# Graph attention layer followed by a gated mixture-of-experts feed-forward block

A Trainium2 kernel in raw Bass, and a series of changes to it. Each change is traced through the code, then its result is given.

The kernel runs `attention_block` and then `ffn_block`, each as one instruction stream per engine, ordered by counting semaphores. The feed-forward part has `NS` steps, one per tile and expert: a loop over slots `u` runs the first expert layer `Z1` = 4 steps ahead and the second `Z2` = 2 steps ahead of the output layer, `y_layer`. For that layer VectorE forms differences of half-row blocks in `g2`, ScalarE and VectorE split them into `h2_hi` and `h2_lo`, each with two slots, and TensorE accumulates seven block products over the eight experts in four banks of `m_ps`. `t4_ready`, `h2_hi_ready`, `h2_lo_ready` and `step_done` carry each step from engine to engine. At the last step the split runs in two pieces, `y_layer` follows `LAST_ORDER` with `product_done` counts, and VectorE combines the products under `last_ready`.

## The inputs

The reference program's inputs, by name, type and shape:

~~~text
x: float32 [16, 1024, 256]
adj: int32 [16, 1024, 1024]
L0_gnn_W: float32 [256, 256]
L0_gnn_a: float32 [512]
L0_ffn_Wr: float32 [256, 8]
L0_ffn_br: float32 [8]
L0_ffn_W1: float32 [8, 256, 256]
L0_ffn_b1: float32 [8, 256]
L0_ffn_g1: float32 [8, 256]
L0_ffn_be1: float32 [8, 256]
L0_ffn_m1: float32 [8, 256]
L0_ffn_v1: float32 [8, 256]
L0_ffn_W2: float32 [8, 256, 256]
L0_ffn_b2: float32 [8, 256]
L0_ffn_g2: float32 [8, 256]
L0_ffn_be2: float32 [8, 256]
L0_ffn_m2: float32 [8, 256]
L0_ffn_v2: float32 [8, 256]
L0_ffn_Wo: float32 [8, 256, 256]
L0_ffn_bo: float32 [8, 256]
~~~

## The kernel

This version passes the check below. Parts that the changes do not touch are left out, as marked.

~~~python
from contextlib import ExitStack
import concourse.bass as bass
import concourse.mybir as mybir
FP32 = mybir.dt.float32
FP32R = mybir.dt.float32r
INT32 = mybir.dt.int32
ALU = mybir.AluOpType
ACT = mybir.ActivationFunctionType
AX = mybir.AxisListType
P = 128
BANK = 512
LN_EPS = 1e-5
BN_EPS = 1e-3
SLOPE = 0.2
EDGE_UNIT = 2.0 ** -64
TINY = 1e-30
DMA = 16
def wait(eng, sem, value):
    if isinstance(value, int) and value <= 0:
        return
    eng.wait_ge(sem, value)
def bits(ap):
    return ap.bitcast(FP32)
def split_matmul(pe, out, w_hi, w_lo, x_hi, x_lo, first, last):
    pe.matmul(out, w_hi, x_hi, start=first, stop=False)
    pe.matmul(out, w_hi, x_lo, start=False, stop=False)
    return pe.matmul(out, w_lo, x_hi, start=False, stop=last)
class TileNorm:
    def __init__(self, keep, sem, minus_half, ln_eps, CT, D):
        self.CT, self.minus_half, self.ln_eps = CT, minus_half, ln_eps
        self.xn = keep("ffn_xn", [P, CT, D])
        self.stats, self.mv = keep("ffn_stats", [P, CT, 6]), keep("ffn_mv", [P, CT, 2])
        self.vareps, self.rstd = keep("ffn_vareps", [P, CT]), keep("ffn_rstd", [P, CT])
        self.stat, self.mv_ready, self.vareps_ready = sem("ffn_stat"), sem("ffn_mv_ready"), sem("ffn_vareps_ready")
        self.rstd_ready, self.xn_ready = sem("ffn_rstd_ready"), sem("ffn_xn_ready")
    def statistics(self, dve, x1, x1_in, turn, rows=None):
        dve.wait_ge(x1_in, DMA * turn)
        for s in range(self.CT) if rows is None else rows:
            dve.bn_stats(self.stats[:, s, :], x1[:, s, :]).then_inc(self.stat, 1)
    def mean_var(self, dve, n, waited):
        if not waited:
            dve.wait_ge(self.stat, self.CT * n)
        for s in range(self.CT):
            last = dve.bn_aggr(self.mv[:, s, :], self.stats[:, s, :])
        last.then_inc(self.mv_ready, 1)
    def deviation(self, pool, n):
        pool.wait_ge(self.mv_ready, n)
        pool.tensor_tensor(self.vareps[:, :], self.mv[:, :, 1], self.ln_eps[:, :], ALU.add) \
            .then_inc(self.vareps_ready, 1)
        pool.wait_ge(self.vareps_ready, n)
        pool.tensor_tensor(self.rstd[:, :], self.vareps[:, :], self.minus_half[:, :], ALU.pow) \
            .then_inc(self.rstd_ready, 1)
    def normalise(self, dve, x1, n):
        dve.wait_ge(self.rstd_ready, n)
        for s in range(self.CT):
            last = dve.tensor_scalar(self.xn[:, s, :], x1[:, s, :], self.mv[:, s, 0:1], self.rstd[:, s:s + 1],
                                     ALU.subtract, ALU.mult)
        last.then_inc(self.xn_ready, 1)
def program(nc, x, adj, W, a, Wr, br, W1, b1, g1, be1, m1, v1, W2, b2, g2, be2, m2, v2, Wo, bo, out):
    B, N, D = x.shape
    E = Wr.shape[1]
    KB = D // P
    TB = N // P
    CT = BANK // P
    CH = N // BANK
    assert B % 2 == 0 and D == 2 * P and CH == 2 and E == 8 and TB == 8
    x1_dram = nc.dram_tensor("x1_scratch", [CH, B, P, CT, D], FP32, kind="Internal").ap()
    w_dram = nc.dram_tensor("w_scratch", [E, CH, BANK], FP32, kind="Internal").ap()
    wo_dram = nc.dram_tensor("wo_scratch", [E, P, 2, 7, P], FP32, kind="Internal").ap()
    persistent = ExitStack()
    with persistent:
        def keep(name, shape, dt=FP32):
            return persistent.enter_context(nc.sbuf_tensor(name, shape, dt))
# ... lines 74 to 83 left out
        def keep_sem(name):
            return persistent.enter_context(nc.semaphore(name))
# ... lines 86 to 92 left out
def attention_block(nc, x, adj, W, a, W1, W2, x1_dram, ident, minus_half, ln_eps, w12_hi, w12_lo, feat_sum,
                    small_dram, small_sb, norm, ffn_x1, ffn_x1_in):
    B, N, D = x.shape
    E = W1.shape[0]
    KB, TB, CT = D // P, N // P, BANK // P
    PAIRS = B // 2
    UT = 2 * TB
    DX = D + 2
    HEADS = TB // 2
    Wr, br, bo, bn1, bn2 = small_dram
    wr_sb, br_sb, bo_sb, bn_scale, bn_shift = small_sb
    EK = E * KB
    NORM_SLOT = UT - 7
    EP = E // PAIRS
    TASKS = 2 * EP
    TASK_SLOTS = UT // TASKS
    assert E % PAIRS == 0 and UT % TASKS == 0
    ctx = ExitStack()
    with ctx:
        def sb(name, shape, dt=FP32):
            return ctx.enter_context(nc.sbuf_tensor(name, shape, dt))
        def ps(name, shape, dt=FP32):
            return ctx.enter_context(nc.psum_tensor(name, shape, dt))
        def sem(name):
            return ctx.enter_context(nc.semaphore(name))
# ... lines 118 to 164 left out
        S = {n: sem(n) for n in names}
        def tile_at(k, u, off, last):
            t = u + off
            ok = (t >= 0 or not isinstance(k, int)) and (t < UT or not last)
            return ok, t, k * UT + (t + 1)
        def head_at(k, u, last, ahead=3):
            g = u + ahead
            if g < 0:
                return None
            off = g // TB + 1
            return None if last and off >= 2 else (off, g % TB)
        def stats_at(k, u, last):
            found = head_at(k, u, last, 4)
            return found if found and found[1] < HEADS else None
        def task_at(k, i):
            return i // EP, k * EP + i % EP
        def first_head(j):
            return (pT_ps[j // 2][:, (j % 2) * 2 * KB:(j % 2 + 1) * 2 * KB, :].rearrange("p t c -> p (t c)"),
                    upper[j // 2][:, (j % 2) * BANK:(j % 2 + 1) * BANK].rearrange("p (k c) -> p k c", k=KB),
                    (head_ps, attn_ps)[j % 2])
        def later_head(j):
            return head_ps[:, 0, :], hT[:, :, :], head_ps
        def parity(t):
            return (t // TB) % 2
        block = ctx.enter_context(nc.Block())
        @block.sync
        def _(sp):
# ... lines 192 to 195 left out
            def load_x(b, i, j):
                h = slice(2 * j, 2 * j + 2)
                sp.dma_start(x_sb[i][:, h, :], x[b].rearrange("(t p) d -> p t d", p=P)[:, h, :]) \
                    .then_inc(x_in[i][j], DMA)
            def load_adj(b, it, i):
                sp.dma_start(adj_sb[i][:, :], adj[b, it * P:(it + 1) * P, :]).then_inc(adj_in[i], DMA)
# ... lines 202 to 215 left out
            def load_weights(k, i):
                layer, e = task_at(k, i)
                sp.dma_start(w_stage[i % 2][:, :].rearrange("p (k d) -> p k d", k=KB),
                             (W1, W2)[layer][e].rearrange("(k p) d -> p k d", p=P)).then_inc(stage_in[i % 2], DMA)
            def slot(k, u, last):
                ok, t, n = tile_at(k, u, 1, last)
                if ok:
                    wait(sp, S["x1_ready"], n)
                    it = t % TB
                    sp.dma_start(x1_dram[it // CT, 2 * k + t // TB, :, it % CT, :],
# ... lines 226 to 229 left out
                if ok:
                    wait(sp, S["masked_ready"], n - 2)
                    load_adj(2 * k + t // TB, t % TB, t % 2)
                if u >= 0 and u % TASK_SLOTS == TASK_SLOTS // 2:
                    i = u // TASK_SLOTS + 1
                    if i < TASKS or not last:
                        wait(sp, S["w12_lo_ready"], k * TASKS + (i - 1))
                        load_weights(k + i // TASKS, i % TASKS)
                if last and u == NORM_SLOT - 1:
# ... lines 239 to 254 left out
        def _(pool):
# ... lines 256 to 269 left out
            def head_rstd(c, i):
                pool.wait_ge(S["xs_mv_ready"], c)
                pool.tensor_tensor(xs_vareps[:, i, :], xs_mv[:, i, :, 1], ln_eps[:, 0:2], ALU.add) \
                    .then_inc(S["xs_vareps_ready"], 1)
                pool.wait_ge(S["xs_vareps_ready"], c)
                pool.tensor_tensor(xs_rstd[:, i, :], xs_vareps[:, i, :], minus_half[:, 0:2], ALU.pow) \
                    .then_inc(S["xs_rstd_ready"], 1)
            def split_weights_lo(k, i):
                layer, e = task_at(k, i)
                pool.wait_ge(S["w12_hi_ready"], k * TASKS + (i + 1))
                pool.tensor_tensor(w12_lo[:, layer, e, :], w_stage[i % 2][:, :], bits(w12_hi[:, layer, e, :]),
                                   ALU.subtract).then_inc(S["w12_lo_ready"], 1)
            def slot(k, u, last):
                ok, t, n = tile_at(k, u, 2, last)
# ... lines 284 to 334 left out
        def _(pe):
# ... lines 336 to 345 left out
            def head_transpose(b, j, i, turn, first=False):
                xT, _, _ = (first_head if first else later_head)(j)
                if j == 0:
                    wait(pe, S["ej_rows_ready"], b)
                elif not first:
                    pe.wait_ge(S["wh_lo_ready"], b * TB + 2 * j)
# ... lines 352 to 369 left out
            def spread_ej(b, i):
                pe.wait_ge(S["wh_lo_ready"], b * TB + TB)
                for t in range(TB):
                    at = (t % CT) * P
                    last = pe.transpose(head_ps[:, t // CT, at:at + P],
                                        e_cols[i][:, t ^ 1, 1:2].to_broadcast([P, P]), ident[:, :])
                    if t % CT == CT - 1:
                        last.then_inc(S["ej_rows_psum"], 1)
            def slot(k, u, last_pair):
# ... lines 379 to 382 left out
                if ok:
                    pe.wait_ge(S["probs_ready"], n)
                    wait(pe, S["pT_lo_ready"], n - 2)
                    for j in range(TB):
                        last = pe.transpose(pT_ps[t % 2][:, j, :], scores[t % 4][:, j * P:(j + 1) * P], ident[:, :])
# ... lines 388 to 391 left out
                if ok:
                    pe.wait_ge(S["pT_lo_ready"], n)
                    wait(pe, S["x1_ready"], n - 2)
                    i, acc = parity(t), attn_ps[:, t % 2, 0:D]
                    for j in range(TB):
# ... lines 397 to 422 left out
        def _(act):
            act.wait_ge(S["wT_ready"], 1)
            act.activation(wx[:, :, :], head_ps[:, :, 0:DX], ACT.Copy).then_inc(S["wx_ready"], 1)
            def head_hT(b, j, first=False):
                xT, hT_j, _ = (first_head if first else later_head)(j)
                act.wait_ge(S["hT_psum"], b * HEADS + (j + 1))
                act.activation(hT_j.rearrange("p k c -> p (k c)"), xT, ACT.Copy) \
                    .then_inc(S["hT_ready"], 1)
            def head_wh(b, j, i, first=False):
                _, _, acc = (first_head if first else later_head)(j)
                act.wait_ge(S["xs_rstd_ready"], b * HEADS + (j + 1))
                for c in range(2):
                    t = 2 * j + c
                    act.wait_ge(S["wh_ready"], b * TB + (t + 1))
                    act.activation(wh_hi[i][:, t, :], acc[:, 1 - c, 0:D], ACT.Copy,
                                   scale=xs_rstd[:, j, 1 - c:2 - c]).then_inc(S["wh_hi_ready"], 1)
            def head_ej(b, i):
                for h in range(2):
                    act.wait_ge(S["ej_rows_psum"], 2 * b + (h + 1))
                    last = act.activation(ej_rows[i][:, h * BANK:(h + 1) * BANK], head_ps[:, h, :], ACT.Copy,
                                          scale=-EDGE_UNIT)
                last.then_inc(S["ej_rows_ready"], 1)
            def split_weights_hi(k, i):
                layer, e = task_at(k, i)
                act.wait_ge(stage_in[i % 2], DMA * (k * EP + (i // 2 + 1)))
                act.activation(w12_hi[:, layer, e, :], w_stage[i % 2][:, :], ACT.Copy).then_inc(S["w12_hi_ready"], 1)
            def relu(k, u, last):
                ok, t, n = tile_at(k, u, 5, last)
                if ok:
                    act.wait_ge(S["masked_ready"], n)
                    wait(act, S["lrelu_ready"], n - 2)
                    act.activation(upper[t % 2][:, :], scores[t % 4][:, :], ACT.Relu, scale=1.0 - 1.0 / SLOPE,
                                   bias=e_cols[parity(t)][:, (t % TB) ^ 1, 0:1]).then_inc(S["upper_ready"], 1)
            def upper_half(k, u, last):
                ok, t, n = tile_at(k, u, 3, last)
                if ok:
                    act.wait_ge(S["pT_ready"], n)
                    wait(act, S["attn_ready"], n - 2)
                    act.activation(pT_hi[t % 2][:, :, :], pT_ps[t % 2][:, :, :], ACT.Copy) \
                        .then_inc(S["pT_hi_ready"], 1)
            def slot(k, u, last):
# ... lines 464 to 483 left out
                if ok:
                    act.wait_ge(S["lrelu_ready"], n)
                    act.activation(neg_max[:, c], row_max[:, c], ACT.Copy, scale=-1.0).then_inc(S["negmax_ready"], 1)
                if post:
                    act.wait_ge(S["x1_negmean_ready"], pn)
# ... lines 489 to 512 left out
        def _(dve):
# ... lines 514 to 525 left out
            def head_stats(b, j, i, turn):
                dve.wait_ge(x_in[i][j], DMA * turn)
                for c in range(2):
                    dve.bn_stats(xs_stats[:, j, c, :], x_sb[i][:, 2 * j + c, :]).then_inc(S["xs_stat"], 1)
            def head_mean_var(b, j, waited):
                if not waited:
                    dve.wait_ge(S["xs_stat"], 2 * (b * HEADS + (j + 1)))
                for c in range(2):
                    last = dve.bn_aggr(xs_mv[:, j, 1 - c, :], xs_stats[:, j, c, :])
                last.then_inc(S["xs_mv_ready"], 1)
            def head_wh(b, j, i, first=False):
                _, _, acc = (first_head if first else later_head)(j)
                for c in range(2):
# ... lines 539 to 543 left out
                    dve.scalar_tensor_tensor(wh_lo[i][:, t, :], acc[:, 1 - c, 0:D], rstd, bits(wh_hi[i][:, t, :]),
                                             ALU.mult, ALU.subtract).then_inc(S["wh_lo_ready"], 1)
            def slot(k, u, last):
                head = head_at(k, u, last)
# ... lines 548 to 578 left out
                if ok:
                    dve.wait_ge(adj_in[t % 2], DMA * (k * (UT // 2) + (t // 2 + 1)))
                    if t % TB == 0:
                        dve.wait_ge(S["ej_rows_ready"], 2 * k + (t // TB + 1))
                    wait(dve, S["pT_ready"], n - 4)
                    dve.scalar_tensor_tensor(scores[t % 4][:, :], adj_sb[t % 2][:, :], 0.0, ej_rows[parity(t)][:, :],
                                             ALU.is_equal, ALU.add).then_inc(S["masked_ready"], 1)
                ok, t, n = tile_at(k, u, 3, last)
                if ok:
                    if stats:
                        dve.wait_ge(S["xs_stat"], 2 * ((2 * k + stats[0]) * HEADS + stats[1] + 1))
                    dve.wait_ge(S["pT_hi_ready"], n)
                    wait(dve, S["attn_ready"], n - 2)
                    dve.tensor_tensor(pT_lo[t % 2][:, :, :], pT_ps[t % 2][:, :, :], bits(pT_hi[t % 2][:, :, :]),
                                      ALU.subtract).then_inc(S["pT_lo_ready"], 1)
                if stats:
                    head_mean_var(2 * k + stats[0], stats[1], ok)
# ... lines 596 to 603 left out
            def invert_sum(c, n):
                dve.wait_ge(S["den_ready"], n)
                dve.reciprocal(row_inv[:, c:c + 1], row_den[:, c:c + 1]).then_inc(S["inv_ready"], 1)
# ... lines 607 to 627 left out
            BIAS, GAMMA, BETA, MEAN, VAR = range(5)
# ... lines 629 to 645 left out
                slot(PAIRS - 1, u, True)
def ffn_block(nc, B, Wo, x1_dram, w_dram, wo_dram, out, ident, minus_half, node_table, w12_hi, w12_lo,
              wr_sb, br_sb, bo_sb, bn_scale, bn_shift, norm, x1_first, x1_first_in):
    TB, D = node_table.shape[1], node_table.shape[2]
    E, KB = wr_sb.shape[2], D // P
    CT, CH = BANK // P, TB * P // BANK
    TILES = B * CH
    NS = TILES * E
    HALF = BANK // 2
    Z1, Z2 = 4, 2
    XB = 4
    assert B >= 3 and KB == 2 and CT == 4 and CH == 2
    B12, B11, B22, B21, T1, T3, T2, T4 = range(8)
    A21, A11, A22, A12, S1, S3, S2, S4 = range(8)
    P1, P6, P2, P7, P5, P4, P3 = range(7)
    U3, U4, C22, C21, C12 = range(5)
    PRODUCTS = ((P1, A11, B11), (P2, A12, B21), (P5, S1, T1), (P7, S3, T3), (P6, S2, T2), (P3, S4, B22), (P4, A22, T4))
    OPENERS = (P1, P2, P5, P3)
    LAST_ORDER = (0, 1, 5, 4, 3, 6, 2)
    ctx = ExitStack()
    with ctx:
        def sb(name, shape, dt=FP32):
            return ctx.enter_context(nc.sbuf_tensor(name, shape, dt))
        def ps(name, banks):
            return ctx.enter_context(nc.psum_tensor(name, [P, banks, BANK], FP32))
        def sem(name):
            return ctx.enter_context(nc.semaphore(name))
        gate = [sb(f"gate_row{i}", [P, BANK]) for i in range(2)]
        wo_ops = [sb(f"wo_ops{i}", [P, 2, 7, P], FP32R) for i in range(2)]
        logits, expd, w_sb = (sb(f"gate_{n}", [P, TB, E]) for n in ("logits", "expd", "w"))
        top, total, inv = (sb(f"gate_{n}", [P, TB]) for n in ("top", "total", "inv"))
        x1_sb = [x1_first] + [sb(f"ffn_x1{i}", [P, CT, D]) for i in range(1, XB)]
        half_shift, shift = sb("ffn_half_shift", [P, CT]), sb("ffn_shift", [P, CT])
        xT_hi = [sb(f"xT_hi{i}", [P, KB, BANK], FP32R) for i in range(2)]
        xT_lo = [sb(f"xT_lo{i}", [P, KB, BANK], FP32R) for i in range(2)]
        h1 = sb("h1", [P, KB, BANK])
        h1_hi = [sb(f"h1_hi{i}", [P, KB, BANK], FP32R) for i in range(2)]
        h1_lo = [sb(f"h1_lo{i}", [P, KB, BANK], FP32R) for i in range(2)]
        h2 = sb("h2", [P, KB, BANK])
        g2 = sb("h2_sums", [P, 8, HALF])
        h2_hi = [sb(f"h2_hi{i}", [P, 7, HALF], FP32R) for i in range(2)]
        h2_lo = [sb(f"h2_lo{i}", [P, 7, HALF], FP32R) for i in range(2)]
# ... lines 688 to 698 left out
        def m_at(q):
            return m_ps[:, q // 2, (q % 2) * HALF:(q % 2 + 1) * HALF]
# ... lines 701 to 711 left out
        S = {n: sem(f"ffn_{n}") for n in names}
        COMBINES = 4
        def is_step(s):
            return 0 <= s < NS
        def sums_home(e):
            return ((e - 1) % 3, (e - 1) // 3) if e else (3, 0)
        def tile_due(u, at, ahead):
            t = u // E + ahead
            return t if u % E == at and 0 <= t < TILES else None
        block = ctx.enter_context(nc.Block())
        @block.sync
        def _(sp):
            def load_sums(e):
                i, _ = sums_home(e)
                for m in range(KB):
                    sp.dma_start(wo_sums[i][:, (1 - m):4:2, :],
                                 Wo[e].rearrange("(k p) d -> p k d", p=P)[:, :, m * P:(m + 1) * P]) \
                        .then_inc(sums_in[i], DMA)
            def load_gate(s):
                sp.dma_start(gate[s % 2][:, :], w_dram[s % E, (s // E) % CH].partition_broadcast(P)) \
                    .then_inc(gate_in[s % 2], DMA)
            def load_x1(t):
                sp.dma_start(x1_sb[t % XB][:, :, :], x1_dram[t % CH, t // CH]).then_inc(x1_in[t % XB], DMA)
            def rows_out(t):
                return out[t // CH].rearrange("(c s p) d -> c p s d", c=CH, p=P)[t % CH]
            def slot(u):
                e = u + 1
                if 0 <= e < E:
                    sp.wait_ge(S["wo_lo_ready"], e + 1)
                    sp.dma_start(wo_dram[e], bits(wo_ops[e % 2][:, :, :, :])).then_inc(ops_stored[e % 2], DMA)
                    if 1 <= e < E - 3:
                        load_sums(e + 3)
                s = u + 1
                if E <= s < NS:
                    sp.wait_ge(S["step_done"], s - 1)
                    if s < E + 2:
                        sp.wait_ge(ops_stored[s % 2], DMA * (E // 2))
                    sp.dma_start(bits(wo_ops[s % 2][:, :, :, :]), wo_dram[s % E]).then_inc(ops_in[s % 2], DMA)
                t = tile_due(u, 6, -1)
                if t is not None:
# ... lines 752 to 754 left out
                if t is not None:
                    wait(sp, stored[t % XB], DMA * (t // XB))
                    load_x1(t)
                s = u + Z2 + 2
                if u >= -Z2 and s < NS:
                    sp.wait_ge(S["gated_ready"], s - 1)
                    load_gate(s)
            for e in range(2):
# ... lines 763 to 778 left out
            for i in range(XB):
                sp.wait_ge(stored[i], DMA * (TILES // XB + (1 if i == t % XB else 0)))
            for i in range(2):
                sp.wait_ge(ops_stored[i], DMA * (E // 2))
# ... lines 783 to 794 left out
            def slot(u):
                t = tile_due(u, 4, 2)
                if t is not None:
                    norm.deviation(pool, t + 1)
                    shift_rows(t + 1)
# ... lines 800 to 802 left out
        def _(pe):
            def transpose_x(acc, d):
                for s in range(CT):
                    last = pe.transpose(acc[:, s * P:(s + 1) * P], norm.xn[:, s, d * P:(d + 1) * P], ident[:, :])
                last.then_inc(S["xT_psum"], 1)
            def transpose_y(acc, half):
                blocks = ((comb[:, C12, :], comb[:, C22, :]), (prod[:, P2, :], comb[:, C21, :]))[half]
                for s in range(CT // 2):
                    for d in range(KB):
                        last = pe.transpose(acc[:, s * D + d * P:s * D + (d + 1) * P],
                                            blocks[d][:, s * P:(s + 1) * P], ident[:, :])
                last.then_inc(S["out_psum"], 1)
            def z_layer(layer, e, m, x_hi, x_lo):
                acc = z_ps[:, (z1_bank, z2_bank)[layer][m], :]
                for k in range(KB):
                    at = slice(k * D + m * P, k * D + (m + 1) * P)
                    done = split_matmul(pe, acc, w12_hi[:, layer, e, at], w12_lo[:, layer, e, at], x_hi[:, k, :],
                                        x_lo[:, k, :], k == 0, k == KB - 1)
                done.then_inc(S[("z1_ready", "z2_ready")[layer]], 1)
            def y_layer(e, w, x_hi, x_lo, final):
                for q, a, t in PRODUCTS if not final else [PRODUCTS[i] for i in LAST_ORDER]:
                    if final and t == T2:
                        pe.wait_ge(S["h2_lo_ready"], NS + 1)
                    w_hi, w_lo, x = w[:, 0, a - 1, :], w[:, 1, a - 1, :], t - 1
                    pe.matmul(m_at(q), w_hi, x_hi[:, x, :], start=e == 0 and q in OPENERS, stop=False,
                              skip_group_check=True)
                    pe.matmul(m_at(q), w_hi, x_lo[:, x, :], start=False, stop=False, skip_group_check=True)
                    done = pe.matmul(m_at(q), w_lo, x_hi[:, x, :], start=False, stop=e == E - 1, skip_group_check=True)
                    if final and q != P5:
                        done.then_inc(S["product_done"], 1)
                done.then_inc(S["step_done"], 1)
            def transpose_gate():
                pe.wait_ge(S["w_ready"], 1)
                for it in range(TB):
                    last = pe.transpose(m_ps[0:E, it // CT, (it % CT) * P:(it % CT + 1) * P], w_sb[:, it, :],
                                        ident[:, :])
                last.then_inc(S["wT_psum"], 1)
            def gate_bias():
                pe.wait_ge(S["wT_ready"], 1)
                for it in range(TB):
                    last = pe.matmul(m_ps[:, it // 2, (it % 2) * D:(it % 2 + 1) * D], wT_sb[:, it * P:(it + 1) * P],
                                     bo_sb[:, :], start=True, stop=True)
                last.then_inc(S["table_psum"], 1)
            def slot(u):
                s = u + Z2
                if is_step(s):
                    pe.wait_ge(S["h1_lo_ready"], s + 1)
                    wait(pe, S["relu2_ready"], 2 * s - 1)
                    z_layer(1, s % E, 0, h1_hi[s % 2], h1_lo[s % 2])
                    if is_step(s + 1):
# ... lines 853 to 860 left out
                for d in range(KB):
                    t = tile_due(u, 1 + d, 1)
                    if t is not None and u >= 0:
                        pe.wait_ge(norm.xn_ready, t + 1)
                        if d == 0:
                            wait(pe, S["out_ready"], 2 * (t - 2))
                        else:
                            pe.wait_ge(S["xT_lo_ready"], 2 * t + 1)
                        transpose_x(turn, d)
                for h in range(2):
                    t = tile_due(u, 3 + h, -1)
                    if t is not None:
                        pe.wait_ge(S["comb_ready"], COMBINES * (t + 1))
                        if h == 0:
                            wait(pe, S["xT_lo_ready"], 2 * min(t + 3, TILES))
                        else:
                            pe.wait_ge(S["out_ready"], 2 * t + 1)
                        transpose_y(turn, h)
                s = u
                if is_step(s):
                    pe.wait_ge(S["h2_lo_ready"], s + 1)
                    if s < E:
                        pe.wait_ge(S["wo_lo_ready"], s + 1)
                    else:
                        pe.wait_ge(ops_in[s % 2], DMA * (s // 2 - E // 2 + 1))
                    if s == 0:
                        pe.wait_ge(S["table_ready"], 1)
                    elif s % E == 0:
                        pe.wait_ge(S["prod_ready"], 2 * (s // E))
                    y_layer(s % E, wo_ops[s % 2], h2_hi[s % 2], h2_lo[s % 2], s == NS - 1)
                s = u + Z1
                if is_step(s):
                    i = (s // E) % 2
                    if s % E == 0:
                        pe.wait_ge(S["xT_lo_ready"], 2 * (s // E + 1))
                    wait(pe, S["relu2_ready"], 2 * (s - 1))
                    wait(pe, S["h1_ready"], 2 * (s - 1) + 1)
                    z_layer(0, s % E, 0, xT_hi[i], xT_lo[i])
                    wait(pe, S["h1_ready"], 2 * s)
                    z_layer(0, s % E, 1, xT_hi[i], xT_lo[i])
            transpose_x(turn, 0)
            transpose_x(z_ps[:, 2, :], 1)
            for it in range(TB):
                for d in range(KB):
                    at = (it * KB + d) * P
                    last = pe.transpose(m_ps[:, at // BANK, at % BANK:at % BANK + P],
                                        node_table[:, it, d * P:(d + 1) * P], ident[:, :])
            last.then_inc(S["featT_psum"], 1)
# ... lines 909 to 917 left out
            for i, (h, acc) in enumerate(((1, turn), (0, z_ps[:, 2, :]))):
                pe.wait_ge(S["last_ready"], (5, 8)[i])
                transpose_y(acc, h)
        @block.scalar
        def _(act):
            def upper_x(acc, t, d):
                act.wait_ge(S["xT_psum"], 2 * t + (d + 1))
                act.activation(xT_hi[t % 2][:, d, :], acc, ACT.Copy).then_inc(S["xT_hi_ready"], 1)
            def normalise(t, half):
                act.wait_ge(S["shift_ready"], t)
                wait(act, S["xT_psum"], 2 * t)
                for s in range(half * CT // 2, (half + 1) * CT // 2):
                    last = act.activation(norm.xn[:, s, :], x1_sb[t % XB][:, s, :], ACT.Identity,
                                          bias=shift[:, s:s + 1], scale=norm.rstd[:, s:s + 1])
                if half == 1:
                    last.then_inc(norm.xn_ready, 1)
            def copy_gate():
                act.wait_ge(S["wT_psum"], 1)
                act.activation(wT_sb, m_ps[0:E, 0:2, :].rearrange("e k c -> e (k c)"), ACT.Copy) \
                    .then_inc(S["wT_ready"], 1)
            def copy_gate_bias():
                act.wait_ge(S["table_psum"], 1)
                for i in range(2):
                    last = act.activation(w_bo[:, i * CT:(i + 1) * CT, :].rearrange("p t d -> p (t d)"),
                                          m_ps[:, 2 * i:2 * i + 2, :].rearrange("p k c -> p (k c)"), ACT.Copy)
                last.then_inc(S["table_ready"], 1)
            def bn_relu(dst, src, layer, e, m):
                col = slice(e * KB + m, e * KB + m + 1)
                return act.activation(dst, src, ACT.Relu, bias=bn_shift[layer][:, col], scale=bn_scale[layer][:, col])
            def first_relu(s, m):
                if is_step(s):
                    act.wait_ge(S["z1_ready"], 2 * s + (m + 1))
                    wait(act, S["h1_lo_ready"], s)
                    bn_relu(h1[:, m, :], z_ps[:, z1_bank[m], :], 0, s % E, m).then_inc(S["h1_ready"], 1)
            def second_upper(s):
                if is_step(s):
                    parts = ((0, 3), (3, 7)) if s == NS - 1 else ((0, 7),)
                    for a, b in parts:
                        act.wait_ge(S["gated_ready" if b == 3 else "t4_ready"], s + 1)
                        wait(act, S["step_done"], s - 1)
                        act.activation(h2_hi[s % 2][:, a:b, :], g2[:, 1 + a:1 + b, :], ACT.Copy) \
                            .then_inc(S["h2_hi_ready"], 1)
            def weight_upper(e):
                act.wait_ge(S["wo_sum_ready"], 4 * (e + 1))
                wait(act, S["step_done"], e - 1)
                wait(act, ops_stored[e % 2], DMA * (e // 2))
                act.activation(wo_ops[e % 2][:, 0, :, :], wo_sums[sums_home(e)[0]][:, 1:8, :], ACT.Copy) \
                    .then_inc(S["wo_hi_ready"], 1)
            def slot(u):
                first_relu(u + Z1 - 1, 1)
                s = u + Z2
                if is_step(s):
                    wait(act, S["gated_ready"], s)
                    for m in range(KB):
                        act.wait_ge(S["z2_ready"], 2 * s + (m + 1))
                        bn_relu(h2[:, m, :], z_ps[:, z2_bank[m], :], 1, s % E, m).then_inc(S["relu2_ready"], 1)
                s = u + Z1 - 1
                if is_step(s):
                    act.wait_ge(S["h1_ready"], 2 * (s + 1))
                    wait(act, S["z2_ready"], 2 * (s - 1))
                    act.activation(h1_hi[s % 2][:, :, :], h1[:, :, :], ACT.Copy).then_inc(S["h1_hi_ready"], 1)
                if u == -2:
                    copy_gate()
# ... lines 981 to 986 left out
                if t is not None and u >= 0 and t < TILES - 1:
                    act.wait_ge(S["step_done"], E * (t + 1))
                    wait(act, S["out_psum"], 2 * t)
                    act.activation(prod[:, 0:4, :].rearrange("p q c -> p (q c)"),
                                   m_ps[:, 0:2, :].rearrange("p k c -> p (k c)"), ACT.Copy).then_inc(S["prod_ready"], 1)
                for d in range(KB):
                    t = tile_due(u, 1 + d, 1)
# ... lines 994 to 1016 left out
        def _(dve):
            def lower_x(acc, t, d):
                dve.wait_ge(S["xT_hi_ready"], 2 * t + (d + 1))
                dve.tensor_tensor(xT_lo[t % 2][:, d, :], acc, bits(xT_hi[t % 2][:, d, :]), ALU.subtract) \
                    .then_inc(S["xT_lo_ready"], 1)
            def add_out(acc, t, half):
                rows = x1_sb[t % XB][:, half * CT // 2:(half + 1) * CT // 2, :].rearrange("p s d -> p (s d)")
                dve.tensor_tensor(rows, acc, rows, ALU.add).then_inc(S["out_ready"], 1)
            def residual(t, half):
                dve.wait_ge(norm.xn_ready, t + 1)
                part, at = slice(half * CT // 2, (half + 1) * CT // 2), (t % CH) * CT + half * CT // 2
                rows = x1_sb[t % XB][:, part, :]
                dve.tensor_tensor(rows, rows, w_bo[:, at:at + CT // 2, :], ALU.add)
            def spread(ap):
                return ap.unsqueeze(1).to_broadcast([P, 2, HALF])
            def combine(t, part):
                def put(dst, left, right):
                    dve.tensor_tensor(dst, left, right, ALU.add).then_inc(S["comb_ready"], 1)
# ... lines 1035 to 1043 left out
            def weight_sums(e):
# ... lines 1045 to 1047 left out
                for dst, left, right, op in ((S1, A21, A22, ALU.add), (S3, A21, A11, ALU.subtract),
                                             (S2, S1, A11, ALU.subtract), (S4, A12, S2, ALU.subtract)):
                    if dst == S2:
                        dve.wait_ge(S["wo_sum_ready"], done + 1)
                    if dst == S4:
                        dve.wait_ge(S["wo_sum_ready"], done + 3)
                    dve.tensor_tensor(s[:, dst, :], s[:, left, :], s[:, right, :], op).then_inc(S["wo_sum_ready"], 1)
            def weight_lower(e):
                dve.wait_ge(S["wo_hi_ready"], e + 1)
                dve.tensor_tensor(wo_ops[e % 2][:, 1, :, :], wo_sums[sums_home(e)[0]][:, 1:8, :],
                                  bits(wo_ops[e % 2][:, 0, :, :]), ALU.subtract).then_inc(S["wo_lo_ready"], 1)
            def slot(u):
                if u == -2:
# ... lines 1061 to 1065 left out
                for i in range(2):
                    t = tile_due(u, i, -1)
                    if t is not None:
                        combine(t, i)
                    t = tile_due(u, 2 + i, 1)
                    if t is not None and u >= 0:
                        lower_x(turn, t, i)
                    t = tile_due(u, 4 + i, -1)
                    if t is not None:
                        dve.wait_ge(S["out_psum"], 2 * t + (i + 1))
                        add_out(turn, t, i)
                    t = tile_due(u, 4 + i, 1)
                    if t is not None and u >= 0:
                        residual(t, i)
                for i in range(2):
                    t = tile_due(u, 2 + i, 2)
                    if t is not None:
                        norm.statistics(dve, x1_sb[t % XB], x1_in[t % XB], t // XB + 1, range(2 * i, 2 * i + 2))
                s = u + Z2 - 1
                if is_step(s):
                    for i, (a, b) in enumerate(((0, 3), (3, 7)) if s == NS - 1 else ((0, 7),)):
                        dve.wait_ge(S["h2_hi_ready"], s + 1 + i)
                        dve.wait_ge(S["t4_ready"], s + 1)
                        dve.tensor_tensor(h2_lo[s % 2][:, a:b, :], g2[:, 1 + a:1 + b, :], bits(h2_hi[s % 2][:, a:b, :]),
                                          ALU.subtract).then_inc(S["h2_lo_ready"], 1)
                s = u + Z2
                if is_step(s):
                    dve.wait_ge(gate_in[s % 2], DMA * (s // 2 + 1))
                    dve.wait_ge(S["relu2_ready"], 2 * (s + 1))
                    wait(dve, S["h2_lo_ready"], s)
                    dve.tensor_tensor(h2_rows, h2[:, :, :], gate[s % 2][:, :].unsqueeze(1).to_broadcast([P, KB, BANK]),
                                      ALU.mult).then_inc(S["gated_ready"], 1)
                s = u + Z1 - 1
                if is_step(s):
                    dve.wait_ge(S["h1_hi_ready"], s + 1)
                    dve.tensor_tensor(h1_lo[s % 2][:, :, :], h1[:, :, :], bits(h1_hi[s % 2][:, :, :]), ALU.subtract) \
                        .then_inc(S["h1_lo_ready"], 1)
                s = u + Z2
                if is_step(s):
                    dve.wait_ge(S["gated_ready"], s + 1)
                    dve.tensor_tensor(g2[:, T1:T1 + 2, :], spread(g2[:, B12, :]), g2[:, B11:B11 + 2, :],
                                      ALU.subtract).then_inc(S["t13_ready"], 1)
                    dve.wait_ge(S["t13_ready"], s + 1)
                    dve.tensor_tensor(g2[:, T2, :], g2[:, B22, :], g2[:, T1, :], ALU.subtract) \
                        .then_inc(S["t2_ready"], 1)
                    dve.wait_ge(S["t2_ready"], s + 1)
                    dve.tensor_tensor(g2[:, T4, :], g2[:, B21, :], g2[:, T2, :], ALU.subtract) \
                        .then_inc(S["t4_ready"], 1)
                t = tile_due(u, 4, 2)
                if t is not None:
                    norm.mean_var(dve, t + 1, False)
                t = tile_due(u, E - 1, 0)
                if t is not None and t < TILES - 1:
                    dve.wait_ge(S["step_done"], E * (t + 1))
                    wait(dve, S["out_psum"], 2 * t)
                    dve.tensor_copy(prod[:, P5:P3 + 1, :].rearrange("p q c -> p (q c)"),
                                    m_ps[:, 2:4, :].rearrange("p k c -> p (k c)")[:, 0:3 * HALF]) \
# ... lines 1123 to 1125 left out
            def softmax():
# ... lines 1127 to 1133 left out
                dve.tensor_tensor(logits[:, :, :], expd[:, :, :], top[:, :].unsqueeze(2).to_broadcast([P, TB, E]),
                                  ALU.subtract).then_inc(S["centred_ready"], 1)
                dve.wait_ge(S["exp_ready"], 1)
                dve.tensor_reduce(total[:, :], expd[:, :, :], AX.X, ALU.add).then_inc(S["total_ready"], 1)
# ... lines 1138 to 1140 left out
                dve.tensor_tensor(w_sb[:, :, :], expd[:, :, :], inv[:, :].unsqueeze(2).to_broadcast([P, TB, E]),
                                  ALU.mult).then_inc(S["w_ready"], 1)
            for d, acc in enumerate((turn, z_ps[:, 2, :])):
                lower_x(acc, 0, d)
            norm.statistics(dve, x1_sb[1], x1_in[1], 1)
            for e in range(2):
                weight_sums(e)
            slot(-Z1)
            softmax()
            for u in range(1 - Z1, NS):
                if u == 0:
                    dve.wait_ge(S["table_ready"], 1)
                    for i in range(2):
                        residual(0, i)
                slot(u)
            def last_sum(dst, left, q):
                dve.tensor_tensor(dst, left, m_at(q), ALU.add).then_inc(S["last_ready"], 1)
            t = TILES - 1
            dve.wait_ge(S["out_psum"], 2 * t)
            dve.wait_ge(S["product_done"], 4)
            dve.tensor_copy(prod[:, P1, :], m_at(P1)).then_inc(S["last_ready"], 1)
            dve.wait_ge(S["last_ready"], 1)
            last_sum(prod[:, P6, :], prod[:, P1, :], P6)
            dve.wait_ge(S["product_done"], 5)
            last_sum(prod[:, P2, :], prod[:, P1, :], P2)
            dve.wait_ge(S["last_ready"], 2)
            last_sum(comb[:, U3, :], prod[:, P6, :], P7)
            dve.wait_ge(S["last_ready"], 4)
            dve.wait_ge(S["step_done"], NS)
            last_sum(comb[:, C21, :], comb[:, U3, :], P4)
            last_sum(comb[:, C22, :], comb[:, U3, :], P5)
            last_sum(comb[:, U4, :], prod[:, P6, :], P5)
            dve.wait_ge(S["last_ready"], 7)
            last_sum(comb[:, C12, :], comb[:, U4, :], P3)
            for i, (h, acc) in enumerate(((1, turn), (0, z_ps[:, 2, :]))):
                dve.wait_ge(S["out_psum"], 2 * t + (i + 1))
                add_out(acc, t, h)
def n_par(t):
    return t % 2
INPUTS = ["x", "adj", "L0_gnn_W", "L0_gnn_a", "L0_ffn_Wr", "L0_ffn_br",
          "L0_ffn_W1", "L0_ffn_b1", "L0_ffn_g1", "L0_ffn_be1", "L0_ffn_m1", "L0_ffn_v1",
          "L0_ffn_W2", "L0_ffn_b2", "L0_ffn_g2", "L0_ffn_be2", "L0_ffn_m2", "L0_ffn_v2", "L0_ffn_Wo", "L0_ffn_bo"]
def kernel(**inputs):
    import numpy as np
    import concourse.bacc as bacc
    from concourse.bass_utils import run_bass_kernel_spmd
    nc = bacc.Bacc("TRN2", target_bir_lowering=False, num_devices=1)
    arrays, args = {}, []
    for name in INPUTS:
        array = np.ascontiguousarray(inputs[name])
        arrays[f"in_{name}"] = array
        args.append(nc.dram_tensor(f"in_{name}", array.shape, mybir.dt.from_np(array.dtype), kind="ExternalInput").ap())
    args.append(nc.dram_tensor("out", arrays["in_x"].shape, FP32, kind="ExternalOutput").ap())
# ... lines 1194 to 1197 left out
~~~

## The check

Each version is built for the chip and then run in the instruction-level simulator with its race detector on. The run must end, and the outputs must be finite and agree with the reference within bounds. A version can fail by a data race (a PSUM bank conflict among them), a semaphore race, a deadlock, NaN or inf, wrong values, a read of memory that it has not written, or a refusal by the build. The simulator fills memory that was never written with NaN and refuses most reads of bytes that still belong to an earlier tile.

## Change 1, to the kernel above

~~~diff
--- before.py
+++ after.py
@@ -661,7 +661,6 @@
     U3, U4, C22, C21, C12 = range(5)
     PRODUCTS = ((P1, A11, B11), (P2, A12, B21), (P5, S1, T1), (P7, S3, T3), (P6, S2, T2), (P3, S4, B22), (P4, A22, T4))
     OPENERS = (P1, P2, P5, P3)
-    LAST_ORDER = (0, 1, 5, 4, 3, 6, 2)
     ctx = ExitStack()
     with ctx:
         def sb(name, shape, dt=FP32):
@@ -819,17 +818,13 @@
                     done = split_matmul(pe, acc, w12_hi[:, layer, e, at], w12_lo[:, layer, e, at], x_hi[:, k, :],
                                         x_lo[:, k, :], k == 0, k == KB - 1)
                 done.then_inc(S[("z1_ready", "z2_ready")[layer]], 1)
-            def y_layer(e, w, x_hi, x_lo, final):
-                for q, a, t in PRODUCTS if not final else [PRODUCTS[i] for i in LAST_ORDER]:
-                    if final and t == T2:
-                        pe.wait_ge(S["h2_lo_ready"], NS + 1)
+            def y_layer(e, w, x_hi, x_lo):
+                for q, a, t in PRODUCTS:
                     w_hi, w_lo, x = w[:, 0, a - 1, :], w[:, 1, a - 1, :], t - 1
                     pe.matmul(m_at(q), w_hi, x_hi[:, x, :], start=e == 0 and q in OPENERS, stop=False,
                               skip_group_check=True)
                     pe.matmul(m_at(q), w_hi, x_lo[:, x, :], start=False, stop=False, skip_group_check=True)
                     done = pe.matmul(m_at(q), w_lo, x_hi[:, x, :], start=False, stop=e == E - 1, skip_group_check=True)
-                    if final and q != P5:
-                        done.then_inc(S["product_done"], 1)
                 done.then_inc(S["step_done"], 1)
             def transpose_gate():
                 pe.wait_ge(S["w_ready"], 1)
@@ -887,7 +882,7 @@
                         pe.wait_ge(S["table_ready"], 1)
                     elif s % E == 0:
                         pe.wait_ge(S["prod_ready"], 2 * (s // E))
-                    y_layer(s % E, wo_ops[s % 2], h2_hi[s % 2], h2_lo[s % 2], s == NS - 1)
+                    y_layer(s % E, wo_ops[s % 2], h2_hi[s % 2], h2_lo[s % 2])
                 s = u + Z1
                 if is_step(s):
                     i = (s // E) % 2
@@ -951,12 +946,9 @@
                     bn_relu(h1[:, m, :], z_ps[:, z1_bank[m], :], 0, s % E, m).then_inc(S["h1_ready"], 1)
             def second_upper(s):
                 if is_step(s):
-                    parts = ((0, 3), (3, 7)) if s == NS - 1 else ((0, 7),)
-                    for a, b in parts:
-                        act.wait_ge(S["gated_ready" if b == 3 else "t4_ready"], s + 1)
-                        wait(act, S["step_done"], s - 1)
-                        act.activation(h2_hi[s % 2][:, a:b, :], g2[:, 1 + a:1 + b, :], ACT.Copy) \
-                            .then_inc(S["h2_hi_ready"], 1)
+                    act.wait_ge(S["t4_ready"], s + 1)
+                    wait(act, S["step_done"], s - 1)
+                    act.activation(h2_hi[s % 2][:, :, :], g2[:, 1:8, :], ACT.Copy).then_inc(S["h2_hi_ready"], 1)
             def weight_upper(e):
                 act.wait_ge(S["wo_sum_ready"], 4 * (e + 1))
                 wait(act, S["step_done"], e - 1)
@@ -1083,11 +1075,10 @@
                         norm.statistics(dve, x1_sb[t % XB], x1_in[t % XB], t // XB + 1, range(2 * i, 2 * i + 2))
                 s = u + Z2 - 1
                 if is_step(s):
-                    for i, (a, b) in enumerate(((0, 3), (3, 7)) if s == NS - 1 else ((0, 7),)):
-                        dve.wait_ge(S["h2_hi_ready"], s + 1 + i)
-                        dve.wait_ge(S["t4_ready"], s + 1)
-                        dve.tensor_tensor(h2_lo[s % 2][:, a:b, :], g2[:, 1 + a:1 + b, :], bits(h2_hi[s % 2][:, a:b, :]),
-                                          ALU.subtract).then_inc(S["h2_lo_ready"], 1)
+                    dve.wait_ge(S["h2_hi_ready"], s + 1)
+                    dve.wait_ge(S["t4_ready"], s + 1)
+                    dve.tensor_tensor(h2_lo[s % 2][:, :, :], g2[:, 1:8, :], bits(h2_hi[s % 2][:, :, :]), ALU.subtract) \
+                        .then_inc(S["h2_lo_ready"], 1)
                 s = u + Z2
                 if is_step(s):
                     dve.wait_ge(gate_in[s % 2], DMA * (s // 2 + 1))
@@ -1156,17 +1147,15 @@
             def last_sum(dst, left, q):
                 dve.tensor_tensor(dst, left, m_at(q), ALU.add).then_inc(S["last_ready"], 1)
             t = TILES - 1
+            dve.wait_ge(S["step_done"], NS)
             dve.wait_ge(S["out_psum"], 2 * t)
-            dve.wait_ge(S["product_done"], 4)
             dve.tensor_copy(prod[:, P1, :], m_at(P1)).then_inc(S["last_ready"], 1)
             dve.wait_ge(S["last_ready"], 1)
             last_sum(prod[:, P6, :], prod[:, P1, :], P6)
-            dve.wait_ge(S["product_done"], 5)
             last_sum(prod[:, P2, :], prod[:, P1, :], P2)
             dve.wait_ge(S["last_ready"], 2)
             last_sum(comb[:, U3, :], prod[:, P6, :], P7)
             dve.wait_ge(S["last_ready"], 4)
-            dve.wait_ge(S["step_done"], NS)
             last_sum(comb[:, C21, :], comb[:, U3, :], P4)
             last_sum(comb[:, C22, :], comb[:, U3, :], P5)
             last_sum(comb[:, U4, :], prod[:, P6, :], P5)
~~~

The change drops the special handling of the last step: `y_layer`, `second_upper` and the `h2_lo` subtraction treat it like any other, and the closing sums start after `step_done` reaches `NS`. Two things are to be checked: whether `step_done` at `NS` covers every `m_ps` product that the closing sums read, and whether the `h2_hi_ready` and `h2_lo_ready` counts awaited at the last step match the increments made.

`y_layer` issues 21 matmuls per call, three for each entry of `PRODUCTS`, and its single `step_done` increment sits on the 21st, the `w_lo` matmul of P4. With one call per step, the count is `NS` only when the last call's 21st matmul has ended. The Trainium skill's page "TensorE: Matmul & The Clock Gate" states that matmuls end in program order, so the other 20 are covered too. `dve.wait_ge(S["step_done"], NS)` stands ahead of the copy of P1, and the reads of P6, P2, P7, P4, P5 and P3 follow it, so all four banks are complete.

At each step `second_upper` makes one copy of `g2[:, 1:8, :]` after `t4_ready` at `s + 1`, and one `h2_hi_ready` increment. The T4 subtraction waits for T2, and T2 for T1 and T3, so all seven blocks are final. The subtraction awaits `s + 1`, which is `NS` at the last step, against `NS` increments.

`h2_lo_ready` also rises once per step, to `NS`. `pe.wait_ge(S["h2_lo_ready"], s + 1)` asks for `NS` at most. The demand for `NS + 1` leaves together with the extra increment.

Verdict: it passes the check.

Result: the version passed the check.

## Change 2, to the kernel above

~~~diff
--- before.py
+++ after.py
@@ -1157,17 +1157,20 @@
                 dve.tensor_tensor(dst, left, m_at(q), ALU.add).then_inc(S["last_ready"], 1)
             t = TILES - 1
             dve.wait_ge(S["out_psum"], 2 * t)
-            dve.wait_ge(S["product_done"], 4)
+            dve.wait_ge(S["product_done"], 1)
             dve.tensor_copy(prod[:, P1, :], m_at(P1)).then_inc(S["last_ready"], 1)
             dve.wait_ge(S["last_ready"], 1)
+            dve.wait_ge(S["product_done"], 2)
+            last_sum(prod[:, P2, :], prod[:, P1, :], P2)
+            dve.wait_ge(S["product_done"], 4)
             last_sum(prod[:, P6, :], prod[:, P1, :], P6)
+            dve.wait_ge(S["last_ready"], 3)
             dve.wait_ge(S["product_done"], 5)
-            last_sum(prod[:, P2, :], prod[:, P1, :], P2)
-            dve.wait_ge(S["last_ready"], 2)
             last_sum(comb[:, U3, :], prod[:, P6, :], P7)
             dve.wait_ge(S["last_ready"], 4)
+            dve.wait_ge(S["product_done"], 6)
+            last_sum(comb[:, C21, :], comb[:, U3, :], P4)
             dve.wait_ge(S["step_done"], NS)
-            last_sum(comb[:, C21, :], comb[:, U3, :], P4)
             last_sum(comb[:, C22, :], comb[:, U3, :], P5)
             last_sum(comb[:, U4, :], prod[:, P6, :], P5)
             dve.wait_ge(S["last_ready"], 7)
~~~

The change reorders the closing sums and gives the reads of P1, P2 and P4 from `m_ps` an earlier threshold, a `product_done` count that follows the product's place in `LAST_ORDER`. Two things are to be checked: whether each `last_ready` threshold still covers the `prod` and `comb` blocks read after it, and whether no vector read of an `m_ps` bank can coincide with a matmul still writing another product in that bank.

The `last_ready` increments now come in the order P1 copy, P2, P6, U3, C21, C22, U4, C12. U3 reads `prod[:, P6, :]` after the wait for 3, which is P6. C21 and C22 read U3 after 4, and C12 reads U4 after 7. TensorE's wait for 5 covers P2 and C21, and its wait for 8 covers the rest. The thresholds hold.

`m_at(q)` places P1 and P6 in the two halves of bank 0. `LAST_ORDER` issues P1, P2, P3, P6, P7, P4, P5, so `product_done` at 1 releases `dve.tensor_copy(prod[:, P1, :], m_at(P1))` with P6 still to come. Between P1 and P6 TensorE waits only for `h2_lo_ready` at `NS + 1`. VectorE's subtraction in an earlier slot supplies that count, ahead of the copy, so it says nothing about the copy.

P6's matmul can therefore write bank 0 during the copy's read. The Trainium skill's page "PSUM — Partial Sum Buffer" says such a pair collides even on disjoint columns, with wrong data read. P2 against P7 in bank 1 and P4 against P5 in bank 2 repeat the fault later.

Verdict: it fails with a data race.

Result: the version failed with a data race.

~~~text
PsumBankConflict: PSUM bank conflict (core 0): PE WRITE(m_ps) and the earlier DVE READ(m_ps) both use PSUM bank 3, partitions 0-31, and nothing orders them: the earlier instruction is DVE instruction #3424 and engine PE is only synchronized with DVE instructions through #3423. Two engines may not access one 2048-byte PSUM bank within the same 32-partition quadrant at the same time, reads included and whether or not their bytes overlap (here partitions 0-127 on DVE and 0-127 on PE): the bank is one single-ported RAM per partition and the hardware does not arbitrate. On trn2 the NEFF runs to completion and NRT reports TRAINIUM_NC_ERROR_TYPE_PSUM_COLLISION (NRT_EXEC_COMPLETED_WITH_ERR, code 1004), a colliding read can return corrupted data and a colliding Activation or DVE write is mostly dropped; measured for every pairing of a PE write, an Activation read or write and a DVE read or write in one block, clean across quadrants and across banks. Order the two with a semaphore wait, or put them on different banks. (neuron-cc's scheduler fences such pairs, in a pass concourse does not run; Tile serializes the accesses to each PSUM bank.)
[cut]
~~~

## Change 3, on top of change 1

~~~diff
--- before.py
+++ after.py
@@ -946,9 +946,12 @@
                     bn_relu(h1[:, m, :], z_ps[:, z1_bank[m], :], 0, s % E, m).then_inc(S["h1_ready"], 1)
             def second_upper(s):
                 if is_step(s):
-                    act.wait_ge(S["t4_ready"], s + 1)
-                    wait(act, S["step_done"], s - 1)
-                    act.activation(h2_hi[s % 2][:, :, :], g2[:, 1:8, :], ACT.Copy).then_inc(S["h2_hi_ready"], 1)
+                    parts = ((0, 3), (3, 7)) if s == NS - 1 else ((0, 7),)
+                    for a, b in parts:
+                        act.wait_ge(S["gated_ready" if b == 3 else "t4_ready"], s + 1)
+                        wait(act, S["step_done"], s - 1)
+                        act.activation(h2_hi[s % 2][:, a:b, :], g2[:, 1 + a:1 + b, :], ACT.Copy) \
+                            .then_inc(S["h2_hi_ready"], 1)
             def weight_upper(e):
                 act.wait_ge(S["wo_sum_ready"], 4 * (e + 1))
                 wait(act, S["step_done"], e - 1)
~~~

The change makes `second_upper` write `h2_hi` in two pieces at the last step, the first after `gated_ready` and the second after `t4_ready`. Two things are to be checked: whether the `g2` blocks copied by the first piece are final once `gated_ready` reaches its count, and whether the `h2_hi_ready` wait before the `h2_lo` subtraction covers every `h2_hi` block it reads at the last step.

The first piece copies `g2[:, 1:4, :]`, the blocks B11, B22 and B21. The three subtractions within `g2` that follow the gate product write indices 4 to 7, and the first of them itself waits for `gated_ready` at `s + 1` before reading B12, B11 and B22. The first piece uses that same count, so its source blocks are final.

At step `NS - 1` ScalarE now increments `h2_hi_ready` twice, taking it from `NS - 1` to `NS` after blocks 0 to 2 and to `NS + 1` after blocks 3 to 6. VectorE still issues one subtraction over `h2_hi[s % 2][:, :, :]`, behind `h2_hi_ready` at `s + 1` = `NS` and `t4_ready` at `NS`. One piece is enough for the first wait. The second wait is the very condition that releases ScalarE's second piece, whose `step_done` wait concerns older steps.

So ScalarE's write of blocks 3 to 6 in slot 1 and VectorE's read of them start from the same event with no order between them. If the read goes first, those blocks still hold step `NS - 3`, the slot's previous user, and `h2_lo` is wrong.

Verdict: it fails with a data race.

Result: the version failed with a data race.

~~~text
RaceCondition: Single-core race (core 0)
WRITE(h2_hi1) without proper synchronization with prior op READ(h2_hi1) which is DVE instruction #3422, but this WRITE is only synchronized with DVE instructions through #3421.
Prior Instruction I-29857 : DVE TensorTensor wait:S[ffn_t4_ready]>=256 out=[dt.float32r@h2_lo1_set:[[1792, 128], [1, 1792]]] in=[dt.float32@h2_sums_set+256:[[2048, 128], [1, 1792]], dt.float32@h2_hi1_set:[[1792, 128], [1, 1792]]] op=AluOpType.subtract  update:S[ffn_h2_lo_ready]++1
Current Instruction I-24902 : ACT Activation wait:S[ffn_step_done]>=254 out=[dt.float32r@h2_hi1_set+768:[[1792, 128], [1, 1024]]] in=[dt.float32@h2_sums_set+1024:[[2048, 128], [1, 1024]], 0, 1, 0] func=ActivationFunctionType.Copy  update:S[ffn_h2_hi_ready]++1
~~~

## Change 4, to the kernel above

~~~diff
--- before.py
+++ after.py
@@ -1083,11 +1083,10 @@
                         norm.statistics(dve, x1_sb[t % XB], x1_in[t % XB], t // XB + 1, range(2 * i, 2 * i + 2))
                 s = u + Z2 - 1
                 if is_step(s):
-                    for i, (a, b) in enumerate(((0, 3), (3, 7)) if s == NS - 1 else ((0, 7),)):
-                        dve.wait_ge(S["h2_hi_ready"], s + 1 + i)
-                        dve.wait_ge(S["t4_ready"], s + 1)
-                        dve.tensor_tensor(h2_lo[s % 2][:, a:b, :], g2[:, 1 + a:1 + b, :], bits(h2_hi[s % 2][:, a:b, :]),
-                                          ALU.subtract).then_inc(S["h2_lo_ready"], 1)
+                    dve.wait_ge(S["h2_hi_ready"], s + 1)
+                    dve.wait_ge(S["t4_ready"], s + 1)
+                    dve.tensor_tensor(h2_lo[s % 2][:, :, :], g2[:, 1:8, :], bits(h2_hi[s % 2][:, :, :]), ALU.subtract) \
+                        .then_inc(S["h2_lo_ready"], 1)
                 s = u + Z2
                 if is_step(s):
                     dve.wait_ge(gate_in[s % 2], DMA * (s // 2 + 1))
~~~

The change computes `h2_lo` in one subtraction at every step, the last included, while `second_upper` and `y_layer` stay as they were. Two things are to be checked: whether `h2_hi_ready` at `s + 1` covers all seven `h2_hi` blocks at the last step, and whether `h2_lo_ready` reaches every count that `y_layer` awaits.

`second_upper` still splits the last step: blocks 0 to 2 of `h2_hi` after `gated_ready`, then blocks 3 to 6 after `t4_ready`, with one `h2_hi_ready` increment for each. The `NS - 1` earlier steps gave one increment each, so the first piece brings the count to `NS` and the second to `NS + 1`. The single subtraction waits for `s + 1` = `NS` and for `t4_ready` at `NS`, then reads all seven blocks. Neither wait requires the second piece. ScalarE's write of blocks 3 to 6 of slot 1 therefore races with VectorE's read of them, and the read can take values left by step `NS - 3`.

`h2_lo_ready` now gains one increment per step, `NS` in total, while `y_layer` awaits `NS + 1` before P6 in the last call. TensorE stops there. VectorE then waits for `product_done` at 4, which P6 would supply, so both engines stop for good.

The race is met first. The waits of ScalarE's second piece are `t4_ready` at `NS` and `step_done` at `NS - 2`, and both counts are reached, so it runs before everything stops.

Verdict: it fails with a data race.

Result: the version failed with a data race.

~~~text
RaceCondition: Single-core race (core 0)
WRITE(h2_hi1) without proper synchronization with prior op READ(h2_hi1) which is DVE instruction #3422, but this WRITE is only synchronized with DVE instructions through #3421.
Prior Instruction I-29858 : DVE TensorTensor wait:S[ffn_t4_ready]>=256 out=[dt.float32r@h2_lo1_set:[[1792, 128], [1, 1792]]] in=[dt.float32@h2_sums_set+256:[[2048, 128], [1, 1792]], dt.float32@h2_hi1_set:[[1792, 128], [1, 1792]]] op=AluOpType.subtract  update:S[ffn_h2_lo_ready]++1
Current Instruction I-24903 : ACT Activation wait:S[ffn_step_done]>=254 out=[dt.float32r@h2_hi1_set+768:[[1792, 128], [1, 1024]]] in=[dt.float32@h2_sums_set+1024:[[2048, 128], [1, 1024]], 0, 1, 0] func=ActivationFunctionType.Copy  update:S[ffn_h2_hi_ready]++1
~~~

## Change 5, to the kernel above

~~~diff
--- before.py
+++ after.py
@@ -1161,12 +1161,10 @@
             dve.tensor_copy(prod[:, P1, :], m_at(P1)).then_inc(S["last_ready"], 1)
             dve.wait_ge(S["last_ready"], 1)
             last_sum(prod[:, P6, :], prod[:, P1, :], P6)
-            dve.wait_ge(S["product_done"], 5)
             last_sum(prod[:, P2, :], prod[:, P1, :], P2)
             dve.wait_ge(S["last_ready"], 2)
             last_sum(comb[:, U3, :], prod[:, P6, :], P7)
             dve.wait_ge(S["last_ready"], 4)
-            dve.wait_ge(S["step_done"], NS)
             last_sum(comb[:, C21, :], comb[:, U3, :], P4)
             last_sum(comb[:, C22, :], comb[:, U3, :], P5)
             last_sum(comb[:, U4, :], prod[:, P6, :], P5)
~~~

The change removes two waits from the closing sums, `product_done` at 5 and `step_done` at `NS`, leaving `product_done` at 4 and the `last_ready` waits. Two things are to be checked: whether the remaining waits order the reads of P2 and P7 after the matmuls into their `m_ps` bank, and whether they order the reads of P4 and P5 after the last matmuls of `y_layer`.

In the last call `LAST_ORDER` gives P1, P2, P3, P6, P7, P4, P5, so `product_done` at 4 is the last matmul of P6. Three matmuls each for P7, P4 and P5 remain. P2 and P7 share bank 1, as `m_at` divides the index by two. After the sum into `prod[:, P6, :]`, VectorE goes straight to `last_sum(prod[:, P2, :], prod[:, P1, :], P2)`. P2 itself is finished, but TensorE may be writing P7 in the other half of that bank. The Trainium skill's page "PSUM — Partial Sum Buffer" says a TensorE write and a VectorE read of one bank and quadrant collide whatever the columns, and the reader gets wrong data. The next sum reads P7 itself, equally unordered.

The waits on `last_ready`, at 1, 2, 4 and 7, count VectorE's own increments and say nothing of TensorE. P4 and P5 in bank 2 are thus read with no order after their matmuls, so C21, C22 and U4 can take unfinished sums. This second fault lies further down the queue; the read of P2 is the first to meet a write.

Verdict: it fails with a data race.

Result: the version failed with a data race.

~~~text
PsumBankConflict: PSUM bank conflict (core 0): DVE READ(m_ps) and the earlier PE WRITE(m_ps) both use PSUM bank 4, partitions 0-31, and nothing orders them: the earlier instruction is PE instruction #16812 and engine DVE is only synchronized with PE instructions through #16809. Two engines may not access one 2048-byte PSUM bank within the same 32-partition quadrant at the same time, reads included and whether or not their bytes overlap (here partitions 0-127 on PE and 0-127 on DVE): the bank is one single-ported RAM per partition and the hardware does not arbitrate. On trn2 the NEFF runs to completion and NRT reports TRAINIUM_NC_ERROR_TYPE_PSUM_COLLISION (NRT_EXEC_COMPLETED_WITH_ERR, code 1004), a colliding read can return corrupted data and a colliding Activation or DVE write is mostly dropped; measured for every pairing of a PE write, an Activation read or write and a DVE read or write in one block, clean across quadrants and across banks. Order the two with a semaphore wait, or put them on different banks. (neuron-cc's scheduler fences such pairs, in a pass concourse does not run; Tile serializes the accesses to each PSUM bank.)
[cut]
~~~
